# A change to a kernel

A Trainium2 kernel in raw Bass. Each change is traced through the code before it is run; then its result is given, and at the end why.

## The inputs

From the reference program:

~~~python
kernel_name = 'mk_conv_seq_d4_conv_nchw512_r4_082464'
~~~

The reference program's inputs, by name, type and shape:

~~~text
x: float32 [2, 128, 16, 16]
L0_conv_gn_w: float32 [128]
L0_conv_gn_b: float32 [128]
L0_conv_wq: float32 [128, 128]
L0_conv_bq: float32 [128]
L0_conv_wk: float32 [128, 128]
L0_conv_bk: float32 [128]
L0_conv_wv: float32 [128, 128]
L0_conv_bv: float32 [128]
L0_conv_wp: float32 [128, 128]
L0_conv_bp: float32 [128]
L1_conv_gn_w: float32 [128]
L1_conv_gn_b: float32 [128]
L1_conv_w1: float32 [384, 128]
L1_conv_b1: float32 [384]
L1_conv_w2: float32 [128, 128]
L1_conv_b2: float32 [128]
L2_conv_gn_weight: float32 [128]
L2_conv_gn_bias: float32 [128]
L2_conv_wq: float32 [128, 128]
L2_conv_bq: float32 [128]
L2_conv_wkv: float32 [256, 128]
L2_conv_bkv: float32 [256]
L2_conv_wproj: float32 [128, 128]
L2_conv_bproj: float32 [128]
L3_conv_gn_scale: float32 [128]
L3_conv_gn_bias: float32 [128]
L3_conv_qkv_w: float32 [384, 128]
L3_conv_qkv_b: float32 [384]
L3_conv_proj_w: float32 [128, 128]
L3_conv_proj_b: float32 [128]
~~~

## The kernel

This version passes the check below. Parts that the changes do not touch are left out, as marked.

~~~python
from contextlib import ExitStack
import concourse.bass as bass
from concourse import mybir
F32 = mybir.dt.float32
F32R = mybir.dt.float32r
ACT = mybir.ActivationFunctionType
ALU = mybir.AluOpType
AX_X = mybir.AxisListType.X
B, C, T = 2, 128, 256
HEADS, DH = 8, 16
STACKS, PER = 2, 4
QUAD = 32
PAIRS = HEADS // 2
HALF = C // 2
MAX_ROW = 2 * DH
MULTI = 3
BLOCKS = 4
CHUNK = 128
NCH = T // CHUNK
GROUP = 4
EPS = [1e-5, 1e-5, 1e-5, 1e-6]
SCALE = DH ** -0.5
SCALE_ONE = C ** -0.5
WORK, SLOTS = 3, 2
GN_W, GN_B, BQ, BK, BV, BP = range(6)
NVEC = 6
SEL = 2 * C
SELS = 4
PAIR_COL = SEL + SELS * C
ONES_COL = PAIR_COL + PAIRS
HALF_COL = ONES_COL + 1
NCONST = HALF_COL + 1
STEPS = {
    "moments": {"V": .79}, "group_means": {"P": .1}, "variance": {"V": .39}, "rsqrt": {"G": .5},
    "normalise": {"V": .89}, "project": {"P": .43}, "round": {"A": .36}, "split": {"V": .4},
    "project_v": {"P": .43}, "store_v": {"A": .27}, "place_q": {"P": .44}, "place_k": {"P": .44},
    "store_q": {"A": .48, "V": .6}, "store_k": {"A": .57}, "scores": {"P": .22}, "row_max": {"V": .6},
    "turn_max": {"P": .22}, "store_max": {"A": .26, "V": .33}, "scores_t": {"P": .22}, "exps": {"A": .48},
# ... lines 39 to 41 left out
ONE_HEAD_STEPS = {
    "scores": {"P": .86}, "row_max": {"V": .75}, "exps": {"A": 1.}, "divide": {"V": .85}, "turn_p": {"P": .5},
    "store_p": {"A": .48}, "attend": {"P": .86}, "write": {"S": .1},
}
HANDOVER = {"P": .2, "A": .3, "V": .2, "G": .1, "S": 2.}
READ_BY = {"project": "split", "place_q": "store_q", "place_k": "store_k", "scores": "row_max",
           "scores_t": "exps", "turn_p": "store_p"}
READ_BY_ONE_HEAD = {**READ_BY, "project": "round", "scores": "exps"}
RING_W = ("project", "place_q", "place_k", "scores")
RING_T = ("scores_t", "turn_p")
LEAD = 8.
FAVOURED = {}
def step_needs():
    needs = {}
    for b in range(B):
        for l in range(BLOCKS):
            def step(kind, i, *others):
                needs[kind, l, b, i] = [(k, l, b, j) for k, j in others]
            step("moments", 0)
            if l > 0:
                needs["moments", l, b, 0] = [("residual", l - 1, b, 0)]
            step("group_means", 0, ("moments", 0))
            step("variance", 0, ("group_means", 0))
            step("rsqrt", 0, ("variance", 0))
            step("normalise", 0, ("rsqrt", 0))
            for n in range(2):
                step("project", n, ("normalise", 0), *[("project", 0)] * n)
                step("round", n, ("project", n))
                if l < MULTI:
                    step("split", n, ("round", n))
            step("project_v", 0, ("normalise", 0))
            step("store_v", 0, ("project_v", 0))
            if l < MULTI:
                for n in range(STACKS):
                    step("place_q", n, ("split", 0), *[("place_k", n - 1)] * n)
                    step("place_k", n, ("split", 1), ("place_q", n))
                    step("store_q", n, ("place_q", n))
                    step("store_k", n, ("place_k", n))
                    step("attend", n, ("store_v", 0), *[("exps", PER * n + j) for j in range(PER)],
                         *[("store_out", n - 1)] * n)
                    step("store_out", n, ("attend", n))
                    step("turn_out", n, ("store_out", n), ("store_max", PAIRS - 1), *[("divide", n - 1)] * n)
                    step("divide", n, ("turn_out", n))
                for n in range(PAIRS):
                    step("turn_max", n, ("store_v", 0), ("row_max", 2 * n), ("row_max", 2 * n + 1),
                         *[("store_max", n - 1)] * min(n, 1))
                    step("store_max", n, ("turn_max", n))
                for h in range(HEADS):
                    after = [("scores", h - 1), ("row_max", h - 1), ("scores_t", h - 1), ("exps", h - 1)] * min(h, 1)
                    step("scores", h, ("store_q", h // PER), ("store_k", h // PER), *after[0:1])
                    step("row_max", h, ("scores", h), *after[1:2])
                    step("scores_t", h, ("store_max", h // 2), *after[2:3])
                    step("exps", h, ("scores_t", h), *after[3:4])
                step("turn_back", 0, ("divide", STACKS - 1))
                step("store_attended", 0, ("turn_back", 0))
            else:
                step("scores", 0, ("round", 1))
                step("row_max", 0, ("scores", 0))
                step("exps", 0, ("row_max", 0))
                step("divide", 0, ("exps", 0))
                step("turn_p", 0, ("divide", 0))
                step("store_p", 0, ("turn_p", 0))
                step("attend", 0, ("store_p", 0), ("store_v", 0))
                step("store_attended", 0, ("attend", 0))
                step("write", 0, ("residual", 0))
            step("project_out", 0, ("store_attended", 0))
            step("residual", 0, ("project_out", 0))
    return needs
def plan_order():
    needs = step_needs()
    users = {step: [] for step in needs}
    for step, before in needs.items():
        for other in before:
            users[other].append(step)
    def cost(step):
        return ONE_HEAD_STEPS.get(step[0], STEPS.get(step[0])) if step[1] == MULTI else STEPS[step[0]]
    rest = {}
    def way(step):
        if step not in rest:
            rest[step] = (max(us + HANDOVER[e] for e, us in cost(step).items()) +
                          max([way(user) for user in users[step]], default=0.))
        return rest[step]
    def read_by(step):
        return ((READ_BY if step[1] < MULTI else READ_BY_ONE_HEAD)[step[0]],) + step[1:]
    free = dict.fromkeys(HANDOVER, 0.)
    done, starts, ring_w, ring_t = {}, {}, [], []
    attended_last, probs_of = None, {}
    while len(done) < len(needs):
        best = None
        for step in needs:
            kind, l, b, i = step
            if step in done or any(other not in done for other in needs[step]):
                continue
            awaited = list(needs[step])
            if kind in RING_W and len(ring_w) >= WORK:
                awaited.append(read_by(ring_w[-WORK]))
            if kind in RING_T and len(ring_t) >= SLOTS:
                awaited.append(read_by(ring_t[-SLOTS]))
            if l < MULTI:
                if kind == "attend" and attended_last:
                    awaited.append(("store_out", *attended_last[1:]))
                if kind == "exps" and i in probs_of:
                    awaited.append(("attend", *probs_of[i], i // PER))
                if kind == "scores_t" and i == 0 and ring_t and ring_t[-1][0] == kind and ring_t[-1][3] < HEADS - 1:
                    continue
            if any(other not in done for other in awaited):
                continue
            start = max([done[other] for other in awaited] + [free[e] for e in cost(step)], default=0.)
            rank = (start, -way(step) - LEAD * (b == 0) - FAVOURED.get(kind, 0.))
            if best is None or rank < best[0]:
                best = rank, step, start
        _, step, start = best
        kind, l, b, i = step
        starts[step] = start
        for e, us in cost(step).items():
            free[e] = start + us
        done[step] = max(start + us + HANDOVER[e] for e, us in cost(step).items())
        if kind in RING_W:
            ring_w.append(step)
        if kind in RING_T:
            ring_t.append(step)
        if kind == "attend" and l < MULTI:
            attended_last = step
        if kind == "exps" and l < MULTI:
            probs_of[i] = (l, b)
    return sorted(starts, key=starts.get)
ORDER = None
def attention_blocks(nc: bass.Bass, x, out, vectors, constants, weights):
    order = ORDER or plan_order()
    count, seen = {}, {}
    for kind, l, b, i in order:
        seen[kind] = seen.get(kind, 0) + 1
        count[kind, l, b, i] = seen[kind]
    def nth(kind, l, b, i=0):
        return count[kind, l, b, i]
    with ExitStack() as ctx:
        def sb(name, shape, dt=F32):
            return ctx.enter_context(nc.sbuf_tensor(name, shape, dt))
        def sem(name):
            return ctx.enter_context(nc.semaphore(name))
        xs = [sb(f"xs{b}", [C, T]) for b in range(B)]
        vec = sb("vec", [C, BLOCKS, NVEC])
        const = sb("const", [C, NCONST])
        w = [sb(f"w{l}", [C, 4, C]) for l in range(BLOCKS)]
        ident = const[:, 0:C]
        group_avg = const[:, C:2 * C]
        ones_rows = const[:, ONES_COL:ONES_COL + 1]
        minus_half = const[:, HALF_COL:HALF_COL + 1]
        select = sb("select", [C, PAIRS, SELS, C], F32R)
        bn = [sb(f"bn{b}", [C, 6]) for b in range(B)]
        mom = [sb(f"mom{b}", [C, 3]) for b in range(B)]
        grp = [sb(f"grp{b}", [C, 5]) for b in range(B)]
        hn = [sb(f"hn{b}", [C, T]) for b in range(B)]
        qk = [sb(f"qk{b}", [C, 2, T]) for b in range(B)]
        qk_high = [sb(f"qk_high{b}", [C, 2, T], F32R) for b in range(B)]
# ... lines 197 to 211 left out
        def bank(name):
            return ctx.enter_context(nc.psum_tensor(name, [C, 512], F32))
        ps_w = [bank(f"ps_w{i}") for i in range(WORK)]
        ps_t = [bank(f"ps_t{i}") for i in range(SLOTS)]
        ps_m = [bank(f"ps_m{b}") for b in range(B)]
        ps_o = bank("ps_o")
        x_in = [sem(f"x_in{b}") for b in range(B)]
        const_in = sem("const_in")
        w_in = [sem(f"w_in{l}") for l in range(BLOCKS)]
        out_written = sem("out_written")
        zeros_ready = sem("zeros_ready")
        max_zeros_ready = sem("max_zeros_ready")
        v_ones_ready = sem("v_ones_ready")
        vchain = sem("vchain")
        select_ready = sem("select_ready")
        moments_done = sem("moments_done")
        means_done = sem("means_done")
        variance_ready, rsqrt_ready, h_ready = sem("variance_ready"), sem("rsqrt_ready"), sem("h_ready")
        qk_projected, v_projected = sem("qk_projected"), sem("v_projected")
        qk_rounded, v_stored, qk_split = sem("qk_rounded"), sem("v_stored"), sem("qk_split")
# ... lines 232 to 237 left out
        out_stored, out_turned, divided, out_back = (sem("out_stored"), sem("out_turned"), sem("divided"),
                                                     sem("out_back"))
        p_turned, p_stored = sem("p_turned"), sem("p_stored")
        att_stored, out_projected, x_ready = sem("att_stored"), sem("out_projected"), sem("x_ready")
        w_users = [s for s in order if s[0] in RING_W]
        w_slot = {s: n % WORK for n, s in enumerate(w_users)}
        t_users = [s for s in order if s[0] in RING_T]
        t_slot = {s: n % SLOTS for n, s in enumerate(t_users)}
        o_users = [s for s in order if s[0] == "attend" and s[1] < MULTI]
        block = ctx.enter_context(nc.Block())
        @block.sync
        def _(sp):
            sp.dma_start(xs[0][:, :], x[0]).then_inc(x_in[0], 16)
            sp.dma_start(const[:, :], constants).then_inc(const_in, 16)
            sp.dma_start(vec[:, :, :], vectors).then_inc(const_in, 16)
            sp.dma_start(w[0][:, :], weights[0]).then_inc(w_in[0], 16)
            sp.dma_start(xs[1][:, :], x[1]).then_inc(x_in[1], 16)
            for l in range(1, BLOCKS):
                sp.dma_start(w[l][:, :], weights[l]).then_inc(w_in[l], 16)
            for step in order:
                kind, l, b, i = step
                if kind == "write":
                    sp.wait_ge(x_ready, nth("residual", l, b))
                    sp.dma_start(out[b], xs[b][:, :]).then_inc(out_written, 16)
            sp.wait_ge(out_written, 16 * B)
        @block.gpsimd
        def _(pool):
            for b in range(B):
                nc.gpsimd.memset(neg_max[b][:, :, :, :], 0.0).then_inc(max_zeros_ready, 1)
                nc.gpsimd.memset(q_heads[b][:, :, :].bitcast(F32), 0.0).then_inc(zeros_ready, 1)
                nc.gpsimd.memset(v_heads[b][:, :, :, :], 1.0).then_inc(v_ones_ready, 1)
            pool.wait_ge(const_in, 32)
            for pair in range(PAIRS):
                nc.gpsimd.tensor_scalar(select[:, pair, :, :].rearrange("p s c -> p (s c)"),
                                        const[:, SEL:SEL + SELS * C], const[:, PAIR_COL + pair:PAIR_COL + pair + 1],
                                        1.0, ALU.mult, ALU.mult).then_inc(select_ready, 1)
            for kind, l, b, i in order:
                if kind == "rsqrt":
                    pool.wait_ge(variance_ready, nth("variance", l, b))
                    nc.gpsimd.tensor_tensor(grp[b][:, 2:3], grp[b][:, 1:2], minus_half,
                                            ALU.pow).then_inc(rsqrt_ready, 1)
        @block.tensor
        def _(pe):
            mm = nc.tensor.matmul
            def ring_free(step):
                n = w_users.index(step)
                if n < WORK:
                    return
                kind, *which = w_users[n - WORK]
                l = which[0]
                if kind == "scores":
                    pe.wait_ge(max_done, nth("row_max", *which))
                elif kind == "place_q":
                    pe.wait_ge(q_stored_even, nth("store_q", *which))
                    pe.wait_ge(q_stored_odd, nth("store_q", *which))
                elif kind == "place_k":
                    pe.wait_ge(k_stored, nth("store_k", *which))
                elif l < MULTI:
                    pe.wait_ge(qk_split, nth("split", *which))
                else:
                    pe.wait_ge(qk_rounded, nth("round", *which))
            for step in order:
                kind, l, b, i = step
                multi = l < MULTI
                m = ps_m[b]
                if kind == "group_means":
                    if l == 0:
                        pe.wait_ge(const_in, 32)
                    pe.wait_ge(moments_done, nth("moments", l, b))
                    mm(m[:, 0:2], group_avg, mom[b][:, 0:3:2], start=True, stop=True).then_inc(means_done, 1)
                elif kind == "project":
                    if i == 0:
                        pe.wait_ge(w_in[l], 16)
                        pe.wait_ge(h_ready, nth("normalise", l, b))
                    ring_free(step)
                    mm(ps_w[w_slot[step]][:, 0:T], w[l][:, i, :], hn[b][:, :],
                       start=True, stop=True).then_inc(qk_projected, 1)
                elif kind == "project_v":
                    pe.wait_ge(w_in[l], 16)
                    pe.wait_ge(h_ready, nth("normalise", l, b))
                    for n in range(NCH):
                        last = mm(m[:, n * C:(n + 1) * C], hn[b][:, n * CHUNK:(n + 1) * CHUNK], w[l][:, 2, :],
                                  start=True, stop=True)
                    last.then_inc(v_projected, 1)
                elif kind in ("place_q", "place_k"):
                    k = int(kind == "place_k")
                    pe.wait_ge(qk_split, nth("split", l, b, k))
                    if l == 0:
                        pe.wait_ge(select_ready, (i + 1) * PAIRS // STACKS)
                    ring_free(step)
                    for n in range(2):
# ... lines 329 to 331 left out
                        last = mm(dst, select[:, pair, 2 * k + 1, :], qk_low[b][:, k, :], start=False, stop=True)
                    last.then_inc(k_placed if k else q_placed, 1)
                elif kind == "scores":
                    if multi and i % PER == 0:
# ... lines 336 to 338 left out
                    elif not multi:
                        pe.wait_ge(qk_rounded, nth("round", l, b, 1))
                    ring_free(step)
                    for qc in range(NCH):
# ... lines 343 to 345 left out
                        last = mm(ps_w[w_slot[step]][:, qc * T:(qc + 1) * T], lhs, rhs, start=True, stop=True)
                    last.then_inc(scores_done, 1)
                elif kind == "turn_max":
                    pe.wait_ge(max_done, nth("row_max", l, b, 2 * i + 1))
# ... lines 350 to 393 left out
                elif kind == "turn_p":
# ... lines 395 to 397 left out
                    if prev[0] == "scores_t":
                        pe.wait_ge(exps_done, nth("exps", *prev[1:]))
                    else:
                        pe.wait_ge(p_stored, nth("store_p", *prev[1:3]))
                    for kc in range(NCH):
                        for qc in range(NCH):
                            at = kc * T + qc * CHUNK
                            last = nc.tensor.transpose(ps_t[t_slot[step]][:, at:at + CHUNK],
                                                       p_one[b][:, qc, kc * CHUNK:(kc + 1) * CHUNK], ident)
                    last.then_inc(p_turned, 1)
                elif kind == "turn_out":
                    pe.wait_ge(out_stored, nth("store_out", l, b, i))
                    if i == 0:
                        pe.wait_ge(max_stored_even, nth("store_max", l, b, PAIRS - 1))
                        pe.wait_ge(max_stored_odd, nth("store_max", l, b, PAIRS - 1))
                    else:
                        pe.wait_ge(divided, nth("divide", l, b, i - 1))
                    for qc in range(NCH):
                        at = (i * NCH + qc) * C
                        last = nc.tensor.transpose(m[:, at:at + C], o_raw[b][:, i, qc * CHUNK:(qc + 1) * CHUNK],
                                                   ident)
                    last.then_inc(out_turned, 1)
                elif kind == "turn_back":
                    pe.wait_ge(divided, nth("divide", l, b, STACKS - 1))
                    for qc in range(NCH):
                        last = nc.tensor.transpose(m[:, qc * CHUNK:(qc + 1) * CHUNK], o_tok[b][:, qc, :], ident)
                    last.then_inc(out_back, 1)
                elif kind == "project_out":
                    pe.wait_ge(att_stored, nth("store_attended", l, b))
                    mm(m[:, 0:T], w[l][:, 3, :], att[b][:, :], start=True, stop=True).then_inc(out_projected, 1)
        @block.scalar
        def _(act):
            act.wait_ge(const_in, 32)
            for step in order:
                kind, l, b, i = step
                multi = l < MULTI
                m = ps_m[b]
                if kind == "round":
                    act.wait_ge(qk_projected, nth("project", l, b, i))
                    dst = (qk_high if multi else qk)[b][:, i, :]
                    nc.scalar.activation(dst, ps_w[w_slot["project", l, b, i]][:, 0:T], ACT.Identity,
                                         bias=vec[:, l, BQ + i:BQ + i + 1]).then_inc(qk_rounded, 1)
                elif kind == "store_q":
                    act.wait_ge(q_placed, nth("place_q", l, b, i))
                    if l == 0:
                        act.wait_ge(zeros_ready, b + 1)
                    src = ps_w[w_slot["place_q", l, b, i]][0:HALF, :].rearrange("p (n t) -> p n t", n=2)
                    nc.scalar.activation(q_heads[b][0:HALF, PER * i:PER * (i + 1):2, :], src,
                                         ACT.Copy).then_inc(q_stored_even, 1)
                elif kind == "store_k":
                    act.wait_ge(k_placed, nth("place_k", l, b, i))
                    dst = k_pairs[b][:, 2 * i:2 * i + 2, :].rearrange("p n t -> p (n t)")
                    nc.scalar.activation(dst, ps_w[w_slot["place_k", l, b, i]][:, :], ACT.Identity,
                                         bias=ones_rows).then_inc(k_stored, 1)
                elif kind == "store_v":
                    act.wait_ge(v_projected, nth("project_v", l, b))
                    if multi:
                        if l == 0:
                            act.wait_ge(v_ones_ready, b + 1)
                        dst = v_heads[b][:, :, :, 0:DH].rearrange("p c h d -> p (c h) d")
                        src = m[:, 0:NCH * C].rearrange("p (c d) -> p c d", d=DH)
                    else:
                        dst = v_one[b][:, :, :].rearrange("p c d -> p (c d)")
                        src = m[:, 0:NCH * C]
                    nc.scalar.activation(dst, src, ACT.Copy).then_inc(v_stored, 1)
                elif kind == "store_max":
                    act.wait_ge(max_turned, nth("turn_max", l, b, i))
                    nc.scalar.activation(q_heads[b][MAX_ROW:MAX_ROW + 1, 2 * i, :], m[0:1, 0:T],
                                         ACT.Copy).then_inc(max_stored_even, 1)
                elif kind == "exps" and multi:
                    act.wait_ge(scores_t_done, nth("scores_t", l, b, i))
                    if i % PER == 0:
                        users = [s for s in order[:order.index(step)] if s[0] == "attend" and s[3] == i // PER]
                        if users:
                            act.wait_ge(attended, nth(*users[-1]))
                    src = ps_t[t_slot["scores_t", l, b, i]][:, :]
                    nc.scalar.activation(probs[:, i, :, :].rearrange("p c t -> p (c t)"), src, ACT.Exp,
                                         scale=SCALE).then_inc(exps_done, 1)
                elif kind == "exps":
                    act.wait_ge(max_done, nth("row_max", l, b, 0))
                    for qc in range(NCH):
                        src = ps_w[w_slot["scores", l, b, 0]][:, qc * T:(qc + 1) * T]
                        last = nc.scalar.activation(p_one[b][:, qc, :], src, ACT.Exp, scale=SCALE_ONE,
                                                    bias=neg_max_s[b][:, qc:qc + 1],
                                                    accum_out=sums[b][:, qc:qc + 1])
                    last.then_inc(exps_done, 1)
                elif kind == "store_p":
                    act.wait_ge(p_turned, nth("turn_p", l, b))
                    nc.scalar.activation(pt_one[b][:, :, :].rearrange("p c t -> p (c t)"),
                                         ps_t[t_slot["turn_p", l, b, 0]][:, :], ACT.Copy).then_inc(p_stored, 1)
                elif kind == "store_out":
                    act.wait_ge(attended, nth("attend", l, b, i))
                    nc.scalar.activation(o_raw[b][:, i, :], ps_o[:, i * T:(i + 1) * T],
                                         ACT.Copy).then_inc(out_stored, 1)
                elif kind == "store_attended":
                    if multi:
                        act.wait_ge(out_back, nth("turn_back", l, b))
                    else:
                        act.wait_ge(attended, nth("attend", l, b, 0))
                    nc.scalar.activation(att[b][:, :], m[:, 0:T], ACT.Identity,
                                         bias=vec[:, l, BV:BV + 1]).then_inc(att_stored, 1)
        @block.vector
        def _(dve):
            links = [0]
            def link(ins):
                links[0] += 1
                ins.then_inc(vchain, 1)
                dve.wait_ge(vchain, links[0])
            tt, ts, stt = nc.vector.tensor_tensor, nc.vector.tensor_scalar, nc.vector.scalar_tensor_tensor
            for step in order:
                kind, l, b, i = step
                multi = l < MULTI
                m = ps_m[b]
                if kind == "moments":
                    if l == 0:
                        dve.wait_ge(x_in[b], 16)
                    else:
                        dve.wait_ge(x_ready, nth("residual", l - 1, b))
                    link(nc.vector.bn_stats(bn[b][:, :], xs[b][:, :]))
                    link(nc.vector.bn_aggr(mom[b][:, 0:2], bn[b][:, :]))
                    stt(out=mom[b][:, 2:3], in0=mom[b][:, 0:1], scalar=mom[b][:, 0:1], in1=mom[b][:, 1:2],
                        op0=ALU.mult, op1=ALU.add).then_inc(moments_done, 1)
                elif kind == "variance":
                    g = grp[b]
                    if l == 0:
                        dve.wait_ge(const_in, 32)
                    dve.wait_ge(means_done, nth("group_means", l, b))
                    link(ts(g[:, 0:1], m[:, 0:1], m[:, 0:1], m[:, 1:2], ALU.mult, ALU.subtract))
                    ts(g[:, 1:2], g[:, 0:1], -1.0, EPS[l], ALU.mult, ALU.add).then_inc(variance_ready, 1)
                elif kind == "normalise":
                    g = grp[b]
                    dve.wait_ge(rsqrt_ready, nth("rsqrt", l, b))
                    link(ts(g[:, 3:4], g[:, 2:3], vec[:, l, GN_W:GN_W + 1], None, ALU.mult))
                    link(ts(g[:, 4:5], m[:, 0:1], g[:, 3:4], vec[:, l, GN_B:GN_B + 1], ALU.mult, ALU.subtract))
                    ts(hn[b][:, :], xs[b][:, :], g[:, 3:4], g[:, 4:5], ALU.mult, ALU.subtract).then_inc(h_ready, 1)
                elif kind == "split":
                    dve.wait_ge(qk_rounded, nth("round", l, b, i))
                    stt(out=qk_low[b][:, i, :], in0=ps_w[w_slot["project", l, b, i]][:, 0:T],
                        scalar=vec[:, l, BQ + i:BQ + i + 1], in1=qk_high[b][:, i, :].bitcast(F32),
                        op0=ALU.add, op1=ALU.subtract).then_inc(qk_split, 1)
                elif kind == "store_q":
                    dve.wait_ge(q_placed, nth("place_q", l, b, i))
                    if l == 0:
                        dve.wait_ge(zeros_ready, b + 1)
                    src = ps_w[w_slot["place_q", l, b, i]][HALF:C, :].rearrange("p (n t) -> p n t", n=2)
                    nc.vector.tensor_copy(q_heads[b][HALF:C, PER * i + 1:PER * (i + 1):2, :],
                                          src).then_inc(q_stored_odd, 1)
                elif kind == "row_max":
                    dve.wait_ge(scores_done, nth("scores", l, b, i))
                    src = ps_w[w_slot["scores", l, b, i]][:, :].rearrange("p (c t) -> p c t", c=NCH)
                    if l == 0:
                        dve.wait_ge(max_zeros_ready, b + 1)
                    red = nc.vector.tensor_reduce(neg_max[b][:, i // 2, :, QUAD * (i % 2)], src, AX_X, ALU.max,
                                                  negate=True)
                    if multi:
                        red.then_inc(max_done, 1)
                    else:
                        link(red)
                        ts(neg_max_s[b][:, :], neg_max[b][:, 0, :, 0], SCALE_ONE, None, ALU.mult).then_inc(max_done, 1)
                elif kind == "store_max":
                    dve.wait_ge(max_turned, nth("turn_max", l, b, i))
                    row = HALF + MAX_ROW
                    nc.vector.tensor_copy(q_heads[b][row:row + 1, 2 * i + 1, :],
                                          m[QUAD:QUAD + 1, 0:T]).then_inc(max_stored_odd, 1)
                elif kind == "divide" and multi:
                    dve.wait_ge(out_turned, nth("turn_out", l, b, i))
                    src = m[:, i * NCH * C:(i + 1) * NCH * C].rearrange("p (n e) -> p n e", e=2 * DH)
                    link(nc.vector.reciprocal(rden[b][:, i, :], src[:, :, DH:DH + 1].rearrange("p n e -> p (n e)")))
                    src = m[:, i * NCH * C:(i + 1) * NCH * C].rearrange("p (c j e) -> p c j e", c=NCH, e=2 * DH)
                    dst = o_tok[b][:, :, i * HALF:(i + 1) * HALF].rearrange("p c (j d) -> p c j d", d=DH)
                    by = rden[b][:, i, :].rearrange("p (c j) -> p c j", c=NCH).unsqueeze(3)
                    tt(dst, src[:, :, :, 0:DH], by.to_broadcast([C, NCH, PER, DH]), ALU.mult).then_inc(divided, 1)
                elif kind == "divide":
                    dve.wait_ge(exps_done, nth("exps", l, b, 0))
# ... lines 572 to 575 left out
                elif kind == "residual":
                    dve.wait_ge(out_projected, nth("project_out", l, b))
                    stt(out=xs[b][:, :], in0=m[:, 0:T], scalar=vec[:, l, BP:BP + 1], in1=xs[b][:, :],
                        op0=ALU.add, op1=ALU.add).then_inc(x_ready, 1)
def kernel(**inputs):
    import numpy as np
# ... lines 582 to 603 left out
    vectors = np.zeros((C, BLOCKS, NVEC), np.float32)
    arrays = {"x": np.ascontiguousarray(a["x"].reshape(B, C, T))}
# ... lines 606 to 608 left out
            vectors[:, l, at] = v[l]
    arrays["vectors"] = vectors
    constants = np.zeros((C, NCONST), np.float32)
    constants[:, 0:C] = np.eye(C)
    constants[:, C:2 * C] = np.kron(np.eye(C // GROUP), np.full((GROUP, GROUP), 1.0 / GROUP))
    one, none, gap = np.eye(DH), np.zeros((DH, DH)), np.zeros((DH, HALF - 3 * DH - 1))
    for n, (first, second, third) in enumerate(((one, none, one), (none, one, none),
                                                (one, one, none), (none, none, one))):
        of_head = np.concatenate([first, second, np.zeros((DH, 1)), third, gap], axis=1)
        of_pair = np.kron(np.eye(2), of_head)
        constants[:, SEL + n * C:SEL + (n + 1) * C] = np.tile(of_pair, (PAIRS, 1))
    constants[:, PAIR_COL:PAIR_COL + PAIRS] = np.kron(np.eye(PAIRS), np.ones((C // PAIRS, 1)))
    constants[[MAX_ROW, HALF + MAX_ROW], ONES_COL] = 1.0
    constants[:, HALF_COL] = -0.5
    arrays["constants"] = constants
    nc = bacc.Bacc("TRN2", target_bir_lowering=False, num_devices=1)
    ap = {n: nc.dram_tensor(f"in_{n}", v.shape, mybir.dt.float32, kind="ExternalInput").ap() for n, v in arrays.items()}
    out = nc.dram_tensor("out", (B, C, T), mybir.dt.float32, kind="ExternalOutput").ap()
    attention_blocks(nc, ap["x"], out, ap["vectors"], ap["constants"], [ap[f"w{l}"] for l in range(BLOCKS)])
    r = run_bass_kernel_spmd(nc, [{f"in_{n}": v for n, v in arrays.items()}], core_ids=[0])
    return r.results[0]["out"].reshape(a["x"].shape)
~~~

## The check

Each version is built for the chip and then run in the instruction-level simulator with its race detector on. The run must end, and the outputs must be finite and agree with the reference within bounds. A version can fail by a data race, a semaphore race, a deadlock, NaN or inf, wrong values, a read of memory that it has not written, or a refusal by the build. The simulator fills memory that was never written with NaN and refuses most reads of bytes that still belong to an earlier tile.

## Change 1, to the kernel above

~~~diff
--- before.py
+++ after.py
@@ -24,15 +24,16 @@
 WORK, SLOTS = 3, 2
 GN_W, GN_B, BQ, BK, BV, BP = range(6)
 NVEC = 6
-SEL = 2 * C
 SELS = 4
-PAIR_COL = SEL + SELS * C
+PAIR_COL = 2 * C
 ONES_COL = PAIR_COL + PAIRS
 HALF_COL = ONES_COL + 1
-NCONST = HALF_COL + 1
+EPS_COL = HALF_COL + 1
+NCONST = EPS_COL + 3 * BLOCKS
 STEPS = {
-    "moments": {"V": .79}, "group_means": {"P": .1}, "variance": {"V": .39}, "rsqrt": {"G": .5},
-    "normalise": {"V": .89}, "project": {"P": .43}, "round": {"A": .36}, "split": {"V": .4},
+    "scale_w": {"A": .6}, "select": {"A": .5}, "fold_bias": {"P": .3}, "add_bias": {"V": .07},
+    "moments": {"V": .8}, "group_means": {"P": .15}, "variance": {"V": .19}, "rsqrt": {"G": .5},
+    "normalise": {"V": .33}, "project": {"P": .43}, "round": {"A": .36}, "split": {"V": .4},
     "project_v": {"P": .43}, "store_v": {"A": .27}, "place_q": {"P": .44}, "place_k": {"P": .44},
     "store_q": {"A": .48, "V": .6}, "store_k": {"A": .57}, "scores": {"P": .22}, "row_max": {"V": .6},
     "turn_max": {"P": .22}, "store_max": {"A": .26, "V": .33}, "scores_t": {"P": .22}, "exps": {"A": .48},
@@ -45,10 +46,11 @@
 }
 HANDOVER = {"P": .2, "A": .3, "V": .2, "G": .1, "S": 2.}
 READ_BY = {"project": "split", "place_q": "store_q", "place_k": "store_k", "scores": "row_max",
-           "scores_t": "exps", "turn_p": "store_p"}
+           "scores_t": "exps", "turn_p": "store_p", "fold_bias": "add_bias"}
 READ_BY_ONE_HEAD = {**READ_BY, "project": "round", "scores": "exps"}
-RING_W = ("project", "place_q", "place_k", "scores")
+RING_W = ("fold_bias", "project", "place_q", "place_k", "scores")
 RING_T = ("scores_t", "turn_p")
+WARM_US = .25
 LEAD = 8.
 FAVOURED = {}
 def step_needs():
@@ -57,6 +59,12 @@
         for l in range(BLOCKS):
             def step(kind, i, *others):
                 needs[kind, l, b, i] = [(k, l, b, j) for k, j in others]
+            if b == 0:
+                needs["scale_w", l, 0, 0] = needs["fold_bias", l, 0, 0] = [("project_v", l - 1, 1, 0)] * min(l, 1)
+                step("add_bias", 0, ("fold_bias", 0))
+            if b == l == 0:
+                for n in range(PAIRS):
+                    step("select", n, ("select", n - 1) if n else ("scale_w", 0))
             step("moments", 0)
             if l > 0:
                 needs["moments", l, b, 0] = [("residual", l - 1, b, 0)]
@@ -66,14 +74,18 @@
             step("normalise", 0, ("rsqrt", 0))
             for n in range(2):
                 step("project", n, ("normalise", 0), *[("project", 0)] * n)
+                needs["project", l, b, n].append(("scale_w", l, 0, 0))
                 step("round", n, ("project", n))
+                needs["round", l, b, n].append(("add_bias", l, 0, 0))
                 if l < MULTI:
                     step("split", n, ("round", n))
             step("project_v", 0, ("normalise", 0))
+            needs["project_v", l, b, 0].append(("scale_w", l, 0, 0))
             step("store_v", 0, ("project_v", 0))
             if l < MULTI:
                 for n in range(STACKS):
                     step("place_q", n, ("split", 0), *[("place_k", n - 1)] * n)
+                    needs["place_q", l, b, n].append(("select", 0, 0, 2 * n + 1))
                     step("place_k", n, ("split", 1), ("place_q", n))
                     step("store_q", n, ("place_q", n))
                     step("store_k", n, ("place_k", n))
@@ -124,6 +136,8 @@
     def read_by(step):
         return ((READ_BY if step[1] < MULTI else READ_BY_ONE_HEAD)[step[0]],) + step[1:]
     free = dict.fromkeys(HANDOVER, 0.)
+    landed = {("moments", 0, 0, 0): 3., ("scale_w", 0, 0, 0): 5., ("fold_bias", 0, 0, 0): 5.,
+              ("moments", 0, 1, 0): 5.1}
     done, starts, ring_w, ring_t = {}, {}, [], []
     attended_last, probs_of = None, {}
     while len(done) < len(needs):
@@ -146,7 +160,7 @@
                     continue
             if any(other not in done for other in awaited):
                 continue
-            start = max([done[other] for other in awaited] + [free[e] for e in cost(step)], default=0.)
+            start = max([done[other] for other in awaited] + [free[e] for e in cost(step)] + [landed.get(step, 0.)])
             rank = (start, -way(step) - LEAD * (b == 0) - FAVOURED.get(kind, 0.))
             if best is None or rank < best[0]:
                 best = rank, step, start
@@ -164,9 +178,22 @@
             attended_last = step
         if kind == "exps" and l < MULTI:
             probs_of[i] = (l, b)
+    gap_from, bank_from, warm = 1., 0., 0
+    for step in sorted(starts, key=starts.get):
+        kind, l, b, i = step
+        if "P" not in cost(step):
+            continue
+        t = max(gap_from, bank_from)
+        while t + 2 * WARM_US < starts[step]:
+            starts["warm", 0, 0, warm] = t
+            warm += 1
+            t += WARM_US
+        gap_from = starts[step] + cost(step)["P"]
+        if kind == "attend" and l < MULTI:
+            bank_from = done["store_out", l, b, i]
     return sorted(starts, key=starts.get)
 ORDER = None
-def attention_blocks(nc: bass.Bass, x, out, vectors, constants, weights):
+def attention_blocks(nc: bass.Bass, x, out, vectors, constants, row_selections, weights):
     order = ORDER or plan_order()
     count, seen = {}, {}
     for kind, l, b, i in order:
@@ -183,14 +210,18 @@
         vec = sb("vec", [C, BLOCKS, NVEC])
         const = sb("const", [C, NCONST])
         w = [sb(f"w{l}", [C, 4, C]) for l in range(BLOCKS)]
+        ws = [sb(f"ws{l}", [C, 3, C]) for l in range(BLOCKS)]
+        bias = sb("bias", [C, BLOCKS, 3])
         ident = const[:, 0:C]
         group_avg = const[:, C:2 * C]
         ones_rows = const[:, ONES_COL:ONES_COL + 1]
         minus_half = const[:, HALF_COL:HALF_COL + 1]
+        selections = sb("selections", [C, SELS * C])
+        blank = sb("blank", [C, C])
         select = sb("select", [C, PAIRS, SELS, C], F32R)
         bn = [sb(f"bn{b}", [C, 6]) for b in range(B)]
-        mom = [sb(f"mom{b}", [C, 3]) for b in range(B)]
-        grp = [sb(f"grp{b}", [C, 5]) for b in range(B)]
+        mom = [sb(f"mom{b}", [C, 5]) for b in range(B)]
+        grp = [sb(f"grp{b}", [C, 2]) for b in range(B)]
         hn = [sb(f"hn{b}", [C, T]) for b in range(B)]
         qk = [sb(f"qk{b}", [C, 2, T]) for b in range(B)]
         qk_high = [sb(f"qk_high{b}", [C, 2, T], F32R) for b in range(B)]
@@ -223,7 +254,9 @@
         max_zeros_ready = sem("max_zeros_ready")
         v_ones_ready = sem("v_ones_ready")
         vchain = sem("vchain")
-        select_ready = sem("select_ready")
+        selections_in, select_ready = sem("selections_in"), sem("select_ready")
+        warm_ready = sem("warm_ready")
+        w_scaled, bias_folded, bias_ready = sem("w_scaled"), sem("bias_folded"), sem("bias_ready")
         moments_done = sem("moments_done")
         means_done = sem("means_done")
         variance_ready, rsqrt_ready, h_ready = sem("variance_ready"), sem("rsqrt_ready"), sem("h_ready")
@@ -249,9 +282,8 @@
         def _(sp):
             sp.dma_start(xs[0][:, :], x[0]).then_inc(x_in[0], 16)
             sp.dma_start(const[:, :], constants).then_inc(const_in, 16)
-            sp.dma_start(vec[:, :, :], vectors).then_inc(const_in, 16)
-            sp.dma_start(w[0][:, :], weights[0]).then_inc(w_in[0], 16)
             sp.dma_start(xs[1][:, :], x[1]).then_inc(x_in[1], 16)
+            sp.dma_start(selections[:, :], row_selections).then_inc(selections_in, 16)
             for l in range(1, BLOCKS):
                 sp.dma_start(w[l][:, :], weights[l]).then_inc(w_in[l], 16)
             for step in order:
@@ -267,14 +299,10 @@
                 nc.gpsimd.memset(q_heads[b][:, :, :].bitcast(F32), 0.0).then_inc(zeros_ready, 1)
                 nc.gpsimd.memset(v_heads[b][:, :, :, :], 1.0).then_inc(v_ones_ready, 1)
             pool.wait_ge(const_in, 32)
-            for pair in range(PAIRS):
-                nc.gpsimd.tensor_scalar(select[:, pair, :, :].rearrange("p s c -> p (s c)"),
-                                        const[:, SEL:SEL + SELS * C], const[:, PAIR_COL + pair:PAIR_COL + pair + 1],
-                                        1.0, ALU.mult, ALU.mult).then_inc(select_ready, 1)
             for kind, l, b, i in order:
                 if kind == "rsqrt":
                     pool.wait_ge(variance_ready, nth("variance", l, b))
-                    nc.gpsimd.tensor_tensor(grp[b][:, 2:3], grp[b][:, 1:2], minus_half,
+                    nc.gpsimd.tensor_tensor(grp[b][:, 1:2], grp[b][:, 0:1], minus_half,
                                             ALU.pow).then_inc(rsqrt_ready, 1)
         @block.tensor
         def _(pe):
@@ -287,6 +315,8 @@
                 l = which[0]
                 if kind == "scores":
                     pe.wait_ge(max_done, nth("row_max", *which))
+                elif kind == "fold_bias":
+                    pe.wait_ge(bias_ready, nth("add_bias", *which))
                 elif kind == "place_q":
                     pe.wait_ge(q_stored_even, nth("store_q", *which))
                     pe.wait_ge(q_stored_odd, nth("store_q", *which))
@@ -300,23 +330,40 @@
                 kind, l, b, i = step
                 multi = l < MULTI
                 m = ps_m[b]
-                if kind == "group_means":
+                if kind == "warm":
+                    if i == 0:
+                        pe.wait_ge(warm_ready, 1)
+                    used = [s for s in order[:order.index(step)] if s in o_users]
+                    if used:
+                        pe.wait_ge(out_stored, nth("store_out", *used[-1][1:]))
+                    mm(ps_o[:, 0:C], blank[:, :], blank[:, :], start=True, stop=True)
+                elif kind == "group_means":
                     if l == 0:
                         pe.wait_ge(const_in, 32)
+                    else:
+                        pe.wait_ge(x_ready, nth("residual", l - 1, b))
+                    mm(m[:, 0:3], group_avg, const[:, EPS_COL + 3 * l:EPS_COL + 3 * (l + 1)], start=True, stop=False)
                     pe.wait_ge(moments_done, nth("moments", l, b))
-                    mm(m[:, 0:2], group_avg, mom[b][:, 0:3:2], start=True, stop=True).then_inc(means_done, 1)
+                    mm(m[:, 0:3], group_avg, mom[b][:, 0:5:2], start=False, stop=True).then_inc(means_done, 1)
+                elif kind == "fold_bias":
+                    pe.wait_ge(w_in[l], 16)
+                    ring_free(step)
+                    for n in range(3):
+                        last = mm(ps_w[w_slot[step]][:, n:n + 1], w[l][:, n, :], vec[:, l, GN_B:GN_B + 1],
+                                  start=True, stop=True)
+                    last.then_inc(bias_folded, 1)
                 elif kind == "project":
                     if i == 0:
-                        pe.wait_ge(w_in[l], 16)
+                        pe.wait_ge(w_scaled, nth("scale_w", l, 0))
                         pe.wait_ge(h_ready, nth("normalise", l, b))
                     ring_free(step)
-                    mm(ps_w[w_slot[step]][:, 0:T], w[l][:, i, :], hn[b][:, :],
+                    mm(ps_w[w_slot[step]][:, 0:T], ws[l][:, i, :], hn[b][:, :],
                        start=True, stop=True).then_inc(qk_projected, 1)
                 elif kind == "project_v":
-                    pe.wait_ge(w_in[l], 16)
+                    pe.wait_ge(w_scaled, nth("scale_w", l, 0))
                     pe.wait_ge(h_ready, nth("normalise", l, b))
                     for n in range(NCH):
-                        last = mm(m[:, n * C:(n + 1) * C], hn[b][:, n * CHUNK:(n + 1) * CHUNK], w[l][:, 2, :],
+                        last = mm(m[:, n * C:(n + 1) * C], hn[b][:, n * CHUNK:(n + 1) * CHUNK], ws[l][:, 2, :],
                                   start=True, stop=True)
                     last.then_inc(v_projected, 1)
                 elif kind in ("place_q", "place_k"):
@@ -427,16 +474,30 @@
                     mm(m[:, 0:T], w[l][:, 3, :], att[b][:, :], start=True, stop=True).then_inc(out_projected, 1)
         @block.scalar
         def _(act):
+            act.dma_start(vec[:, :, :], vectors).then_inc(const_in, 16)
+            act.dma_start(w[0][:, :], weights[0]).then_inc(w_in[0], 16)
             act.wait_ge(const_in, 32)
             for step in order:
                 kind, l, b, i = step
                 multi = l < MULTI
                 m = ps_m[b]
-                if kind == "round":
+                if kind == "select":
+                    if i == 0:
+                        act.wait_ge(selections_in, 16)
+                    nc.scalar.activation(select[:, i, :, :].rearrange("p s c -> p (s c)"),
+                                         selections[:, :], ACT.Copy,
+                                         scale=const[:, PAIR_COL + i:PAIR_COL + i + 1]).then_inc(select_ready, 1)
+                elif kind == "scale_w":
+                    act.wait_ge(w_in[l], 16)
+                    nc.scalar.activation(ws[l][:, :, :].rearrange("p n c -> p (n c)"),
+                                         w[l][:, 0:3, :].rearrange("p n c -> p (n c)"), ACT.Copy,
+                                         scale=vec[:, l, GN_W:GN_W + 1]).then_inc(w_scaled, 1)
+                elif kind == "round":
+                    act.wait_ge(bias_ready, nth("add_bias", l, 0))
                     act.wait_ge(qk_projected, nth("project", l, b, i))
                     dst = (qk_high if multi else qk)[b][:, i, :]
                     nc.scalar.activation(dst, ps_w[w_slot["project", l, b, i]][:, 0:T], ACT.Identity,
-                                         bias=vec[:, l, BQ + i:BQ + i + 1]).then_inc(qk_rounded, 1)
+                                         bias=bias[:, l, i:i + 1]).then_inc(qk_rounded, 1)
                 elif kind == "store_q":
                     act.wait_ge(q_placed, nth("place_q", l, b, i))
                     if l == 0:
@@ -495,7 +556,7 @@
                     else:
                         act.wait_ge(attended, nth("attend", l, b, 0))
                     nc.scalar.activation(att[b][:, :], m[:, 0:T], ACT.Identity,
-                                         bias=vec[:, l, BV:BV + 1]).then_inc(att_stored, 1)
+                                         bias=bias[:, l, 2:3]).then_inc(att_stored, 1)
         @block.vector
         def _(dve):
             links = [0]
@@ -503,6 +564,7 @@
                 links[0] += 1
                 ins.then_inc(vchain, 1)
                 dve.wait_ge(vchain, links[0])
+            nc.vector.memset(blank[:, :], 0.0).then_inc(warm_ready, 1)
             tt, ts, stt = nc.vector.tensor_tensor, nc.vector.tensor_scalar, nc.vector.scalar_tensor_tensor
             for step in order:
                 kind, l, b, i = step
@@ -515,25 +577,24 @@
                         dve.wait_ge(x_ready, nth("residual", l - 1, b))
                     link(nc.vector.bn_stats(bn[b][:, :], xs[b][:, :]))
                     link(nc.vector.bn_aggr(mom[b][:, 0:2], bn[b][:, :]))
-                    stt(out=mom[b][:, 2:3], in0=mom[b][:, 0:1], scalar=mom[b][:, 0:1], in1=mom[b][:, 1:2],
+                    ts(mom[b][:, 2:3], mom[b][:, 0:1], -1.0, None, ALU.mult)
+                    stt(out=mom[b][:, 4:5], in0=mom[b][:, 0:1], scalar=mom[b][:, 0:1], in1=mom[b][:, 1:2],
                         op0=ALU.mult, op1=ALU.add).then_inc(moments_done, 1)
                 elif kind == "variance":
-                    g = grp[b]
-                    if l == 0:
-                        dve.wait_ge(const_in, 32)
                     dve.wait_ge(means_done, nth("group_means", l, b))
-                    link(ts(g[:, 0:1], m[:, 0:1], m[:, 0:1], m[:, 1:2], ALU.mult, ALU.subtract))
-                    ts(g[:, 1:2], g[:, 0:1], -1.0, EPS[l], ALU.mult, ALU.add).then_inc(variance_ready, 1)
+                    ts(grp[b][:, 0:1], m[:, 0:1], m[:, 1:2], m[:, 2:3], ALU.mult, ALU.add).then_inc(variance_ready, 1)
                 elif kind == "normalise":
-                    g = grp[b]
                     dve.wait_ge(rsqrt_ready, nth("rsqrt", l, b))
-                    link(ts(g[:, 3:4], g[:, 2:3], vec[:, l, GN_W:GN_W + 1], None, ALU.mult))
-                    link(ts(g[:, 4:5], m[:, 0:1], g[:, 3:4], vec[:, l, GN_B:GN_B + 1], ALU.mult, ALU.subtract))
-                    ts(hn[b][:, :], xs[b][:, :], g[:, 3:4], g[:, 4:5], ALU.mult, ALU.subtract).then_inc(h_ready, 1)
+                    ts(hn[b][:, :], xs[b][:, :], m[:, 0:1], grp[b][:, 1:2], ALU.subtract,
+                       ALU.mult).then_inc(h_ready, 1)
+                elif kind == "add_bias":
+                    dve.wait_ge(bias_folded, nth("fold_bias", l, b))
+                    tt(bias[:, l, :], ps_w[w_slot["fold_bias", l, b, 0]][:, 0:3], vec[:, l, BQ:BV + 1],
+                       ALU.add).then_inc(bias_ready, 1)
                 elif kind == "split":
                     dve.wait_ge(qk_rounded, nth("round", l, b, i))
                     stt(out=qk_low[b][:, i, :], in0=ps_w[w_slot["project", l, b, i]][:, 0:T],
-                        scalar=vec[:, l, BQ + i:BQ + i + 1], in1=qk_high[b][:, i, :].bitcast(F32),
+                        scalar=bias[:, l, i:i + 1], in1=qk_high[b][:, i, :].bitcast(F32),
                         op0=ALU.add, op1=ALU.subtract).then_inc(qk_split, 1)
                 elif kind == "store_q":
                     dve.wait_ge(q_placed, nth("place_q", l, b, i))
@@ -609,6 +670,7 @@
             vectors[:, l, at] = v[l]
     arrays["vectors"] = vectors
     constants = np.zeros((C, NCONST), np.float32)
+    selections = np.zeros((C, SELS * C), np.float32)
     constants[:, 0:C] = np.eye(C)
     constants[:, C:2 * C] = np.kron(np.eye(C // GROUP), np.full((GROUP, GROUP), 1.0 / GROUP))
     one, none, gap = np.eye(DH), np.zeros((DH, DH)), np.zeros((DH, HALF - 3 * DH - 1))
@@ -616,14 +678,16 @@
                                                 (one, one, none), (none, none, one))):
         of_head = np.concatenate([first, second, np.zeros((DH, 1)), third, gap], axis=1)
         of_pair = np.kron(np.eye(2), of_head)
-        constants[:, SEL + n * C:SEL + (n + 1) * C] = np.tile(of_pair, (PAIRS, 1))
+        selections[:, n * C:(n + 1) * C] = np.tile(of_pair, (PAIRS, 1))
     constants[:, PAIR_COL:PAIR_COL + PAIRS] = np.kron(np.eye(PAIRS), np.ones((C // PAIRS, 1)))
     constants[[MAX_ROW, HALF + MAX_ROW], ONES_COL] = 1.0
     constants[:, HALF_COL] = -0.5
-    arrays["constants"] = constants
+    constants[:, EPS_COL:NCONST] = np.kron(EPS, [0.0, 0.0, 1.0])
+    arrays["constants"], arrays["selections"] = constants, selections
     nc = bacc.Bacc("TRN2", target_bir_lowering=False, num_devices=1)
     ap = {n: nc.dram_tensor(f"in_{n}", v.shape, mybir.dt.float32, kind="ExternalInput").ap() for n, v in arrays.items()}
     out = nc.dram_tensor("out", (B, C, T), mybir.dt.float32, kind="ExternalOutput").ap()
-    attention_blocks(nc, ap["x"], out, ap["vectors"], ap["constants"], [ap[f"w{l}"] for l in range(BLOCKS)])
+    attention_blocks(nc, ap["x"], out, ap["vectors"], ap["constants"], ap["selections"],
+                     [ap[f"w{l}"] for l in range(BLOCKS)])
     r = run_bass_kernel_spmd(nc, [{f"in_{n}": v for n, v in arrays.items()}], core_ids=[0])
     return r.results[0]["out"].reshape(a["x"].shape)
~~~

### Trace

1. Hunks in order.
   - Constants: `PAIR_COL = 2 * C`, new `EPS_COL`, `NCONST = EPS_COL + 3 * BLOCKS`.
   - Planner: steps `scale_w`, `select`, `fold_bias`, `add_bias`, `warm`; `fold_bias` joins `RING_W`; `landed` floors some starts.
   - Buffers: `ws`, `bias`, `selections`, `blank`; `mom` has 5 columns, `grp` has 2.
   - Semaphores: `selections_in`, `warm_ready`, `w_scaled`, `bias_folded`, `bias_ready`.
   - Sync and ACT: `vec` and `w[0]` load from ACT. Pool: `select` moves to ACT.
   - PE: warm matmuls into `ps_o`, two-part `group_means`, `fold_bias`, `project` from `ws`.
   - DVE: shorter variance and normalise, `add_bias`, memset of `blank`.
   - Host: epsilon columns and a separate `selections` array.

2. Group statistics. `mom` holds mean in column 0, variance in 1, `-mean` in 2, `mean*mean + var` in 4. `mom[b][:, 0:5:2]` takes columns 0, 2, 4. The epsilon operand is `np.kron(EPS, [0.0, 0.0, 1.0])`, 12 values filling `EPS_COL:NCONST`; averaging four copies leaves eps. So m = mean, -mean, E[x²]+eps, and `variance` gives m0*m1+m2 = var+eps. Pool raises it to -0.5. `normalise` gives (x - mean)*rstd. The values hold.

3. Is the two-part accumulation intact? The first matmul has `start=True, stop=False`, the second `start=False`, to the same columns. PE issues nothing between them but a wait. Its early write is guarded for l>0 by `pe.wait_ge(x_ready, nth("residual", l - 1, b))`, the last reader of that bank; at l=0 the bank has no reader yet. Closed.

4. Does `moments_done` cover the unsignalled `ts(mom[b][:, 2:3], ...)`? It sits before the signalled `stt` on the same engine, and the Trainium skill's Tensor and PSUM pages describe VectorE as a strict FIFO. The skill also warns that a same-engine read-after-write needs a semaphore, but `stt` reads only columns 0 and 1, which `link(bn_aggr)` fenced. PE's read follows the later instruction's completion.

5. Folding algebra. The old form ended as (x-mean)*rstd*GN_W + GN_B. Now `ws` scales each input-channel row by GN_W, and `fold_bias` computes w[:, n, :]^T GN_B for n = 0, 1, 2. `add_bias` adds `vec[:, l, BQ:BV + 1]`, columns 2 to 4, three wide. For V the bias is applied in `store_attended`, after normalised attention whose rows sum to one. `project_out` keeps unscaled `w[l][:, 3, :]`. The values hold.

6. The removed DVE `const_in` wait and moved DMA: who guards `vec`? PE's `fold_bias` waits only `w_in[l]`. Question: does PE wait for 32 on `const_in` earlier? Moments of b=0 start at 3.0 and finish at 3.0+.8+.2 = 4.0, so `group_means(0,0)` starts at 4.0, before `fold_bias` at its floor 5.0. PE's program therefore meets `pe.wait_ge(const_in, 32)` first. Both loads add 16, so 32 needs both. DVE reaches `vec` only behind `bias_folded`; ACT waits 32 at its head. Closed by that order.

7. `w` and `ws`. ACT waits `w_in[l]` before `scale_w`; PE waits `w_scaled` before project and project_v. `scale_w` of l needs `project_v(l-1,1)`, so the counts run 1, 2, 3, 4. `project_out` relies on `fold_bias`'s wait for `w_in[l]`, earlier on PE since round needs add_bias needs fold_bias.

8. `bias` readers. ACT `round` waits `bias_ready`. DVE `split` waits `qk_rounded`, behind that wait, so the DVE read of a DVE write is fenced through ACT. `store_attended` follows `round` on ACT. Each l has its own columns.

9. Ring at the start: fold in slot 0, two projects in slots 1 and 2, and the fourth user meets `pe.wait_ge(bias_ready, nth("add_bias", *which))`, value 1. In the middle and at the last layer the same branch is used; `READ_BY_ONE_HEAD` inherits it. Could projects pass fold and hold slots that need it? Projects wait for `scale_w`, .9 after its start, while fold is ready at the same moment as `scale_w`; fold goes first unless its own ring reader is late. No cycle is seen.

10. `select`. Chain 0..3 on ACT, waiting `selections_in`, scale `PAIR_COL + i`; 0/1 values are exact in F32R. `select_ready` targets are 2 and 4, and the planner makes place_q need select 1 and 3. No consumer of the removed Pool loop remains.

11. Warm matmuls. `blank` is zeroed by DVE, and warm 0 waits `warm_ready`. They write `ps_o[:, 0:C]`. After an attend the planner holds them until `done["store_out", ...]`, and PE waits `out_stored` for that last attend. ACT's earlier work depends only on PE steps placed earlier, so no cycle. The attend matmuls' flags are in lines left out.

12. Inherited ring branch: for `scores` of layer 3, `ring_free` waits `row_max`, while `exps` on ACT also reads the bank. The planner places the third later user after exps, but a plan time is not a semaphore. Adding `fold_bias` and new costs shifts which user follows. For `scores(3,1)` as that user, PE waits `qk_rounded` of round(3,1,1), which covers exps if ACT runs it later. For a layer-2 user of b=1 the scores_t waits may cover it; those lines are left out. This stays a possible race, not an established one.

13. Legality. `normalise` and `variance` use PSUM pointer scalars, which the Trainium skill's PSUM page does not count as tensor inputs. `add_bias` has one PSUM input. Pool touches only SBUF. Growth is about 6.5 KiB net, small.

14. Weighing. No certain fault appears. The riskiest new access is the `vec` read in `fold_bias`, closed by `pe.wait_ge(const_in, 32)` at the earlier `group_means`. The residual doubt is the layer-3 ring slot, which would be a data race. The forecast is a pass.

Verdict before the run: it passes the check (chance of passing: 77 in 100).

### Result

The version passed the check.

## Why change 1 passed

A near version failed with a data race:

~~~text
RaceCondition: Single-core race (core 0)
READ(selections) without proper synchronization with prior op WRITE(selections) that updates selections_in to 16, but this READ only waited on selections_in >= 0. The prior op is SDMA packets on HWDGE queue of SP (qSPDynamicHW) engines 0,1,2,3,4,5,6,7,8,9,10,11,12,13,14,15 (#3 on engine 0).
Prior Instruction I-55 :  SP DMACopy out=[dt.float32@selections_set:[[512, 128], [1, 512]]] in=[dt.float32@in_selections_set:[[512, 128], [1, 512]]] queue=qSPDynamicHW mode=Copy oob_is_err=True cce_op=AluOpType.bypass single_packet=False ant_dge_precooked=True  update:S[selections_in]+=16
[cut]
~~~

From that version to this one:

~~~diff
--- before.py
+++ after.py
@@ -65,5 +65,5 @@
             if b == l == 0:
                 for n in range(PAIRS):
-                    step("select", n, *[("scale_w", 0)])
+                    step("select", n, ("select", n - 1) if n else ("scale_w", 0))
             step("moments", 0)
             if l > 0:
@@ -138,5 +138,5 @@
     free = dict.fromkeys(HANDOVER, 0.)
     landed = {("moments", 0, 0, 0): 3., ("scale_w", 0, 0, 0): 5., ("fold_bias", 0, 0, 0): 5.,
-              ("moments", 0, 1, 0): 4.}
+              ("moments", 0, 1, 0): 5.1}
     done, starts, ring_w, ring_t = {}, {}, [], []
     attended_last, probs_of = None, {}
@@ -341,4 +341,6 @@
                     if l == 0:
                         pe.wait_ge(const_in, 32)
+                    else:
+                        pe.wait_ge(x_ready, nth("residual", l - 1, b))
                     mm(m[:, 0:3], group_avg, const[:, EPS_COL + 3 * l:EPS_COL + 3 * (l + 1)], start=True, stop=False)
                     pe.wait_ge(moments_done, nth("moments", l, b))
~~~

It could most easily have broken at the `selections` DMA. On ACT the only wait for it stands under `if i == 0:`, as `act.wait_ge(selections_in, 16)`, so selects 1 to 3 are covered only if ACT issues select 0 first. ACT issues steps in planner order. This version's `step("select", n, ("select", n - 1) if n else ("scale_w", 0))` forces 0, 1, 2, 3.

In the near version every select depended on `scale_w` alone. Ties in start go to the longer `way`. Only selects 1 and 3 have users, through `("select", 0, 0, 2 * n + 1)`; selects 0 and 2 end at .5 + .3 = .8. An odd select, likely 1, therefore came first with no wait behind it. The message fits: the read of `selections` "only waited on selections_in >= 0", while the SP DMACopy raises it to 16. The reading instruction is cut off, so its index is inferred.

The rule comes from the code and the message: one wait at the first use protects later uses only while the plan keeps that use first. The Trainium skill's DMA page supports it: landed data is known only from the full completion count. The chain also keeps the counting targets 2 and 4 of `select_ready` meaning selects 0 to 1 and 0 to 3; the message shown does not report that failure.

On a chip. No chip run of this version is shown, and a pass in the simulator leaves that open.

The trace in hindsight. Step 10 decided the point that the near run exposes: "Chain 0..3 on ACT, waiting `selections_in`". It did not spell out that selects 1 to 3 carry no wait of their own and that the chain is what covers them; step 14 named the `vec` read as riskiest instead. Step 6's times recount: 3.0 + .8 + .2 = 4.0, ahead of 5.0.

The doubt of step 12, a layer-3 `scores` slot guarded only by `row_max`, did not show as a race in the simulated order; that code still stands. Steps 11 and 12 left doubts on omitted lines (attend flags, `scores_t` waits); the pass settles them, as far as the check goes, for this plan.

To carry over. When one wait under `if i == 0` guards a buffer for several planned steps, check that the dependency graph, not the index, forces step 0 to be issued first on that engine.
